# A change to a kernel

A Trainium2 kernel in raw Bass. Each change is traced through the code before it is run; then its result is given, and at the end why.

## The inputs

The reference program's inputs, by name, type and shape:

~~~text
x: float32 [12500, 64]
src: int32 [400000]
dst: int32 [400000]
edge_attr_64: float32 [400000, 64]
edge_type_16: int32 [400000]
L0_gnn_W: float32 [3, 16, 64, 64]
L0_gnn_W_root: float32 [3, 64, 64]
L0_gnn_bias: float32 [3, 64]
L1_gnn_Wf1: float32 [64, 64]
L1_gnn_bf1: float32 [64]
L1_gnn_Wf2: float32 [64, 64]
L1_gnn_bf2: float32 [64]
L1_gnn_Wl: float32 [64, 64]
L1_gnn_bl: float32 [64]
L1_gnn_gamma: float32 [64]
L1_gnn_beta: float32 [64]
~~~

## The kernel

This version passes the check below. Parts that the changes do not touch are left out, as marked.

~~~python
import concourse.bass as bass
from concourse import mybir
from contextlib import ExitStack
P = 128
N, D, R, E = 12500, 64, 16, 400000
LAYERS = 3
EPS = 1e-5
TILES = -(-N // P)
NP = TILES * P
FULL = N // P
REST = N - FULL * P
C = 5
GE = C * P
NG = E // GE
SLOTS = 5
ITERS = NG // SLOTS
# ... lines 17 to 28 left out
BANK = 512
assert NSG % SITER == 0 and BK * C <= BANK and BK <= P and P * C >= NG and (BK - 2) % 16 == 0
assert NG * GE == E and ITERS * SLOTS == NG and NB * GB == NG and TILES % 2 == 0
# ... lines 32 to 35 left out
def gnn_program(nc, x, src, dst, edge_attr, edge_type, w_rel, w_root, bias,
# ... lines 37 to 46 left out
    with ctx:
# ... lines 48 to 72 left out
        ident = sb("ident", [P, P])
        ones = sb("ones", [P, P])
        before = sb("before", [P, P])
# ... lines 76 to 119 left out
        ps = ctx.enter_context(nc.psum_tensor("ps", [P, 8 * BANK], F32))
        def bank(b, width=BANK):
            return ps[:, b * BANK:b * BANK + width]
# ... lines 123 to 162 left out
        onehot_turned = psem("onehot_turned")
        onehot_t_ready = psem("onehot_t_ready")
# ... lines 165 to 197 left out
        with nc.Block() as block:
# ... lines 199 to 219 left out
            def _(dve):
# ... lines 221 to 227 left out
                nc.vector.tensor_scalar(ident[:, :], iota[:, :], part[:, 0:1], None, ALU.is_equal)
# ... lines 229 to 244 left out
        with nc.Block() as block:
            @block.tensor
            def _(pe):
                nc.tensor.matmul(bank(7), ones[0:1, :], base_f[:, 0:BANK], start=True, stop=True)
                nc.tensor.matmul(bank(6, NG - BANK), ones[0:1, :], base_f[:, BANK:NG], start=True, stop=True)
                for k, w in enumerate((wl_t, wf1_t, wf2_t)):
                    ins = nc.tensor.transpose(ps[0:D, 5 * BANK + k * D:5 * BANK + (k + 1) * D], wraw[:, k, :],
                                              ident[0:D, 0:D])
                ins.then_inc(turned, 1)
                n = 0
                for rows_f in (dst_rows, idx_rows):
                    v = rows_f.rearrange("q (b p c) -> q b p c", b=NB, c=C)
                    for b in range(NB):
                        for c in range(C):
                            if n >= 4:
                                pe.wait_ge(untangled, 1 + n - 3)
                            nc.tensor.transpose(bank(n % 4, GB), v[:, b, :, c], ident[0:GB, 0:GB]).then_inc(turned, 1)
                            n += 1
            @block.vector
            def _(dve):
# ... lines 265 to 269 left out
                for to in (norm, idx):
                    v = to[:, :].rearrange("p (b g c) -> p b g c", b=NB, c=C)
                    for b in range(NB):
                        for c in range(C):
                            dve.wait_ge(turned, n + 2)
                            nc.vector.tensor_copy(v[:, b, :, c], bank(n % 4, GB)).then_inc(untangled, 1)
# ... lines 276 to 279 left out
                nc.vector.tensor_tensor(lv[:, 0:BANK, :], dv[:, 0:BANK, :],
                                        bank(7).unsqueeze(2).to_broadcast([P, BANK, C]), ALU.subtract)
                link(dve, nc.vector.tensor_tensor(lv[:, BANK:NG, :], dv[:, BANK:NG, :],
                                                  bank(6, NG - BANK).unsqueeze(2).to_broadcast([P, NG - BANK, C]),
# ... lines 284 to 328 left out
        def count_pass():
            with nc.Block() as block:
                @block.vector
                def _(dve):
# ... lines 333 to 335 left out
                    def body(i, last):
                        for s in range(SLOTS):
                            if s + 1 < SLOTS:
                                operands(i, s + 1)
                            elif not last:
                                operands(i + 1, 0)
                            n = i * SLOTS + s
                            at = cnt[:, bass.ds(window(dve, i, s), W)]
                            dve.wait_ge(sum_ready, n + 1)
                            dve.wait_ge(sum_taken, n + 2)
                            nc.vector.tensor_tensor(at, at, ps[0:R, s * BANK:s * BANK + W], ALU.add).then_inc(sum_taken, 1)
                    dve.sem_inc(sum_taken, 2)
                    operands(0, 0)
                    with dve.Fori(0, ITERS - 1) as i:
                        body(i, False)
                    body(ITERS - 1, True)
                    dve.wait_ge(sum_taken, NG + 2)
                @block.tensor
                def _(pe):
                    with pe.Fori(0, ITERS) as i:
# ... lines 356 to 365 left out
        def gather_rows(block, frm, zero_first=False):
            @block.gpsimd
            def _(pool):
# ... lines 369 to 375 left out
                with pool.Fori(0, ITERS) as i:
# ... lines 377 to 402 left out
        def layer_pass(layer, first_round):
# ... lines 404 to 406 left out
            with nc.Block() as block:
                @block.sync
                def _(sp):
# ... lines 410 to 414 left out
                    with sp.Fori(0, ITERS) as i:
# ... lines 416 to 419 left out
                def _(act):
                    if first_layer:
                        with act.Fori(0, ITERS) as i:
# ... lines 423 to 427 left out
                def _(dve):
                    dve.sem_inc(sum_taken, SLOTS)
                    dve.sem_inc(filled_done, 1)
                    with dve.Fori(0, ITERS) as i:
                        for s in range(SLOTS):
# ... lines 433 to 457 left out
                            if rank:
                                dve.wait_ge(filled_done, n + 1)
                                nc.vector.tensor_tensor(place[:, :, :], bank(6, C * BK).rearrange(
# ... lines 461 to 470 left out
                            if count or rank:
                                dve.wait_ge(filled_done, n + 1)
                                nc.vector.tensor_tensor(filled[:, :], filled[:, :], bank(7, BK),
# ... lines 474 to 477 left out
                def _(pe):
                    with pe.Fori(0, ITERS) as i:
                        for s in range(SLOTS):
                            n = i * SLOTS + s
                            if count or rank:
                                pe.wait_ge(bucket_ready, n + 1)
                                pe.wait_ge(filled_done, n + 1)
                                if rank:
                                    nc.tensor.matmul(bank(6, C * BK), before_b[:, :], bucket_b[:, :, :].rearrange(
                                        "p c b -> p (c b)"), start=True, stop=False)
                                    for c in range(C - 1):
                                        nc.tensor.matmul(bank(6, C * BK)[:, (c + 1) * BK:C * BK].rearrange(
                                            "p (c b) -> p c b", b=BK), ones_b[:, :], bucket_b[:, c:c + 1, :].to_broadcast(
                                            [P, C - 1 - c, BK]), start=False, stop=(c == C - 2))
                                for c in range(C):
                                    ins = nc.tensor.matmul(bank(7, BK), ones_b[:, :], bucket_b[:, c, :],
                                                           start=(c == 0), stop=(c == C - 1))
                                ins.then_inc(bucket_sums, 1)
                            if first_layer:
                                pe.wait_ge(types_ready, n + 1)
                                for c in range(C):
                                    ins = nc.tensor.transpose(ps[0:R, 2 * BANK + c * P:2 * BANK + (c + 1) * P],
                                                              types[:, s, c, :], ident[:, :])
                                ins.then_inc(types_turned, 1)
                                at = cnt[:, bass.ds(window(pe, i, s), W)]
                                pe.wait_ge(types_t_ready, n + 1)
                                for c in range(C):
                                    ins = nc.tensor.matmul(ps[:, BANK + c * W:BANK + (c + 1) * W], types_t[:, c, :], at,
                                                           start=True, stop=True)
                                ins.then_inc(norms_ready, 1)
                            pe.wait_ge(weights_ready, n + 1)
                            pe.wait_ge(gathered[s], i * (16 * C) + 16 * C)
                            pe.wait_ge(sum_taken, n + SLOTS)
                            for c in range(C):
                                ins = nc.tensor.matmul(ps[0:D, 0:W], rows[:, s, c, :], onehot_w[:, s, c, :],
                                                       start=(c == 0), stop=(c == C - 1))
                            ins.then_inc(sum_ready, 1)
            clear_pass_sems()
        def message_pass(windowed):
            with nc.Block() as block:
                @block.sync
                def _(sp):
                    av = edge_attr.rearrange("(g p c) d -> g p (c d)", p=P, c=C)
                    def body(i, first):
                        for s in range(SLOTS):
                            n = i * SLOTS + s
                            if windowed:
                                row = window(sp, i, s)
                            if not first:
                                sp.wait_ge(scattered[s], i * (16 * C))
                            sp.dma_start(attr[:, s, :, :].rearrange("p c d -> p (c d)"),
                                         av[bass.ds(n, 1), :, :].rearrange("o p f -> p (o f)")
                                         ).then_inc(attr_ready[s], 16)
                            if windowed:
                                sp.dma_start(window_in[:, s, :], wxh[bass.ds(row, W), :]).then_inc(window_ready[s], 16)
                            else:
                                sp.dma_start(idx_ring[:, s, :], dst_idx[:, chunk_cols(i, s)]).then_inc(idx_ready[s], 16)
                            sp.dma_start(slot_ring[:, s, :], etf[:, chunk_cols(i, s)].bitcast(I32)
                                         ).then_inc(slots_ready[s], 16)
                    body(0, True)
                    with sp.Fori(1, ITERS) as i:
                        body(i, False)
                    for s in range(SLOTS):
                        sp.wait_ge(scattered[s], ITERS * 16 * C)
                @block.gpsimd
                def _(pool):
                    def gather(i, s):
                        pool.wait_ge(idx_ready[s], i * 16 + 16)
                        nc.gpsimd.sem_inc(pool_go, 1)
                        for c in range(C):
                            nc.gpsimd.indirect_dma_start(
                                out=rows[:, s, c, :], out_offset=None, in_=wxh,
                                in_offset=bass.IndirectOffsetOnAxis(ap=idx_ring[:, s, c:c + 1], axis=0),
                            ).then_inc(gathered[s], 16)
                    with pool.Fori(0, ITERS) as i:
                        if not windowed:
                            for s in range(SLOTS):
                                gather(i, s)
                        for s in range(SLOTS):
                            pool.wait_ge(slots_ready[s], i * 16 + 16)
                            pool.wait_ge(msg_ready, i * SLOTS + s + 2)
                            nc.gpsimd.sem_inc(pool_go, 1)
                            for c in range(C):
                                nc.gpsimd.indirect_dma_start(
                                    out=bucketed, in_=msgs[:, s, c, :], in_offset=None,
                                    out_offset=bass.IndirectOffsetOnAxis(ap=slot_ring[:, s, c:c + 1], axis=0),
                                ).then_inc(scattered[s], 16)
                @block.tensor
                def _(pe):
                    def turn(i, s):
                        pe.wait_ge(attr_ready[s], i * 16 + 16)
                        nc.tensor.sem_inc(pe_go, 1)
                        for c in range(C):
                            ins = nc.tensor.transpose(ps[0:D, 2 * BANK + c * P:2 * BANK + (c + 1) * P],
                                                      attr[:, s, c, :], ident[:, :])
                        ins.then_inc(attr_turned, 1)
                    def turn_onehot(i, s):
                        if windowed:
                            pe.wait_ge(onehot_made, i * SLOTS + s + 1)
                            nc.tensor.sem_inc(pe_go, 1)
                            for c in range(C):
                                ins = nc.tensor.transpose(ps[0:W, 6 * BANK + c * P:6 * BANK + (c + 1) * P],
                                                          onehot[:, s, c, :], ident[:, :])
                            ins.then_inc(onehot_turned, 1)
                    def hidden(i, s):
                        pe.wait_ge(attr_t_ready, i * SLOTS + s + 1)
                        nc.tensor.sem_inc(pe_go, 1)
                        nc.tensor.matmul(ps[0:D, 4 * BANK:5 * BANK], wf1_t[:, :], attr_t[:, 0:BANK],
                                         start=True, stop=True)
                        nc.tensor.matmul(ps[0:D, 5 * BANK:4 * BANK + GE], wf1_t[:, :], attr_t[:, BANK:GE],
                                         start=True, stop=True).then_inc(hid_ready, 1)
                    def spread_window(i, s):
                        if windowed:
                            pe.wait_ge(onehot_t_ready, i * SLOTS + s + 1)
                            pe.wait_ge(window_ready[s], i * 16 + 16)
                            pe.wait_ge(wrows_ready, i * SLOTS + s + 1)
                            for c in range(C):
                                ins = nc.tensor.matmul(ps[:, c * D:(c + 1) * D], onehot_t[:, c * P:(c + 1) * P],
                                                       window_in[:, s, :], start=True, stop=True)
                            ins.then_inc(wrows_made, 1)
                    def filt(i, s):
                        pe.wait_ge(hid_t_ready, i * SLOTS + s + 1)
                        pe.wait_ge(msg_ready, i * SLOTS + s + 1)
                        for c in range(C):
                            ins = nc.tensor.matmul(ps[:, BANK + c * D:BANK + (c + 1) * D], hid_t[:, c * P:(c + 1) * P],
                                                   wf2_t[:, :], start=True, stop=True)
                        ins.then_inc(filt_ready, 1)
                    def body(i, last):
                        for s in range(SLOTS):
                            hidden(i, s)
                            spread_window(i, s)
                            if s + 1 < SLOTS:
                                turn(i, s + 1)
                                turn_onehot(i, s + 1)
                            elif not last:
# ... lines 613 to 621 stand in the diff
                def _(act):
                    act.sem_inc(wrows_ready, 1)
                    with act.Fori(0, ITERS) as i:
                        for s in range(SLOTS):
                            n = i * SLOTS + s
                            act.wait_ge(attr_turned, n + 1)
                            nc.scalar.copy(attr_t[:, :], ps[0:D, 2 * BANK:2 * BANK + GE]).then_inc(attr_t_ready, 1)
                            if windowed:
                                act.wait_ge(onehot_turned, n + 1)
                                nc.scalar.copy(onehot_t[:, :], ps[0:W, 6 * BANK:6 * BANK + GE]
                                               ).then_inc(onehot_t_ready, 1)
                            act.wait_ge(hid_ready, n + 1)
                            nc.scalar.activation(hid_t[0:D, :], ps[0:D, 4 * BANK:4 * BANK + GE], ACT.Silu,
                                                 bias=bf1_sb[:, 0:1]).then_inc(hid_t_ready, 1)
                            if windowed:
                                act.wait_ge(wrows_made, n + 1)
                                nc.scalar.copy(rows[:, s].rearrange("p c d -> p (c d)"), ps[:, 0:C * D]
                                               ).then_inc(wrows_ready, 1)
                @block.vector
                def _(dve):
                    def window_onehot(i, s):
                        if windowed:
                            make_onehot(i, s, False).then_inc(onehot_made, 1)
                    def body(i, first, last):
                        for s in range(SLOTS):
                            n = i * SLOTS + s
                            if s + 1 < SLOTS:
                                window_onehot(i, s + 1)
                            elif not last:
                                window_onehot(i + 1, 0)
                            nc.vector.tensor_scalar(lo_i[:, s, :], idx[:, chunk_cols(i, s)], 4, P - 1,
                                                    ALU.logical_shift_right, ALU.bitwise_and).then_inc(lo_made, 1)
                            if not first:
                                dve.wait_ge(scattered[s], i * (16 * C))
                            dve.wait_ge(lo_made, n + 1)
                            nc.vector.tensor_copy(msgs[:, s, :, D], lo_i[:, s, :])
                            dve.wait_ge(filt_ready, n + 1)
                            if windowed:
                                dve.wait_ge(wrows_ready, n + 2)
                            else:
                                dve.wait_ge(gathered[s], i * (16 * C) + 16 * C)
                            nc.vector.tensor_tensor(msgs[:, s, :, 0:D], ps[:, BANK:BANK + C * D].rearrange(
                                "p (c d) -> p c d", c=C), rows[:, s], ALU.mult).then_inc(msg_ready, 1)
                    dve.sem_inc(msg_ready, 1)
                    window_onehot(0, 0)
                    body(0, True, False)
                    with dve.Fori(1, ITERS - 1) as i:
                        body(i, False, False)
                    body(ITERS - 1, False, True)
            clear_pass_sems()
        def bucket_plan():
            flat = x1[:, :, :].rearrange("p t d -> p (t d)")
            thr = flat[:, 0:C]
            reach = flat[:, C:C + C * BK].rearrange("p (c b) -> p c b", c=C)
            at = C + C * BK
            whole = flat[:, at:at + BK]
            floor_c = flat[0:BK, at + BK:at + BK + 1]
            groups_c = flat[0:BK, at + BK + 1:at + BK + 2]
            last_c = flat[0:BK, at + BK + 2:at + BK + 3]
            groups_w = flat[0:BK, at + 2 * BK:at + 2 * BK + P]
            at += 2 * BK + P
            part_thr = flat[:, at:at + 1]
            at += 1
            giota_i = flat[0:BK, at:at + NSG].bitcast(I32)
            giota = flat[0:BK, at + NSG:at + 2 * NSG]
            begun = flat[0:BK, at + 2 * NSG:at + 3 * NSG]
            planned = sem("planned")
            with nc.Block() as block:
                @block.gpsimd
                def _(pool):
                    nc.gpsimd.iota(giota_i, pattern=[[1, NSG]], base=0, channel_multiplier=0).then_inc(iota_done, 1)
                @block.vector
                def _(dve):
                    link(dve, nc.vector.tensor_scalar(thr, iota[:, 0:C], float(GE), float(GE), ALU.mult, ALU.add))
                    link(dve, nc.vector.tensor_scalar(part_thr, part[:, :], float(GE * C), None,
                                                      ALU.mult))
                    link(dve, nc.vector.tensor_scalar(thr, thr, part_thr, None, ALU.add))
                    link(dve, nc.vector.tensor_tensor(reach, filled[:, :].unsqueeze(1).to_broadcast([P, C, BK]),
                                                      thr.unsqueeze(2).to_broadcast([P, C, BK]), ALU.is_ge))
                    link(dve, nc.vector.tensor_reduce(whole, reach.rearrange("p c b -> p b c"), axis=AX.X, op=ALU.add))
# ... lines 702 to 733 left out
        def bucket_pass():
            with nc.Block() as block:
                @block.sync
                def _(sp):
                    bv = bucketed.rearrange("(g p c) f -> g p (c f)", p=P, c=C)
                    with sp.Fori(0, NSG // SITER) as i:
# ... lines 740 to 746 left out
                def _(pe):
                    with pe.Fori(0, NSG // SITER) as i:
# ... lines 749 to 755 left out
                def _(dve):
# ... lines 757 to 761 left out
                    def body(i, last):
                        for s in range(SITER):
                            if s + 1 < SITER:
                                place_onehot(i, s + 1)
                            elif not last:
                                place_onehot(i + 1, 0)
                            n = i * SITER + s
                            node = dve.value_load(base_s[0:1, bass.ds(n, 1)], min_val=0, max_val=NP - P)
                            at = agg[:, bass.ds(node, P)]
                            dve.wait_ge(sum_ready, n + 1)
                            dve.wait_ge(sum_taken, n + SITER)
                            nc.vector.tensor_tensor(at, at, ps[0:D, s * BANK:s * BANK + P], ALU.add).then_inc(sum_taken, 1)
                    dve.sem_inc(sum_taken, SITER)
                    place_onehot(0, 0)
                    with dve.Fori(0, NSG // SITER - 1) as i:
                        body(i, False)
                    body(NSG // SITER - 1, True)
# ... lines 779 to 794 left out
        def further_rounds(one_pass):
            with nc.If(if_missed()):
                nc.all_engine_barrier()
                load_windows(dst_missed, base_missed, 0)
                with nc.Fori(0, ROUNDS) as _k:
# ... lines 800 to 825 left out
        def build(layer, centred):
            rel = layer < LAYERS
            last = 2
# ... lines 829 to 836 left out
            with nc.Block() as block:
                @block.scalar
                def _(act):
                    act.sem_inc(evac_s, 2)
                    with act.Fori(0, TILES // 2) as i:
                        for k in range(2):
# ... lines 843 to 851 left out
                            if rel:
                                act.wait_ge(tile_prod, t + 1)
                                act.wait_ge(tile_stored[k], i * 16 + 16)
                                nc.scalar.copy(rel_out[:, k, BANK:2 * BANK],
                                               bank(2 * k + 1)).then_inc(evac_s, 1)
                @block.vector
                def _(dve):
# ... lines 859 to 861 left out
                    with dve.Fori(0, TILES // 2) as i:
                        for k in range(2):
# ... lines 864 to 871 left out
                            nc.vector.tensor_copy(rel_out[:, k, 0:min(width, BANK)],
                                                  bank(2 * k, min(width, BANK)))
# ... lines 874 to 880 left out
                def _(pe):
                    ahead = 2 if centred else 0
                    with pe.Fori(0, TILES // 2) as i:
                        for k in range(2):
                            t = i * 2 + k
                            if centred:
                                pe.wait_ge(tile_in, t + 1)
                                nc.tensor.sem_inc(pe_go, 1)
                                nc.tensor.transpose(ps[0:D, (6 + k) * BANK:(6 + k) * BANK + P], rows_in[:, k, :],
                                                    ident[:, :]).then_inc(tile_turned, 1)
                            pe.wait_ge(tile_feat, t + 1 + ahead)
                            pe.wait_ge(evac_v, t + 1)
                            if rel:
                                pe.wait_ge(evac_s, t + 1)
                                for b in range(2):
                                    nc.tensor.matmul(bank(2 * k + b), feat[0:D, k, :],
# ... lines 897 to 900 left out
                            else:
                                nc.tensor.matmul(bank(2 * k, D), feat[:, k, :], wl_t[:, :],
                                                 start=True, stop=True).then_inc(tile_prod, 1)
                @block.sync
                def _(sp):
                    for k in range(2):
                        sp.sem_inc(tile_stored[k], 16)
                    with sp.Fori(0, TILES // 2) as i:
# ... lines 909 to 918 left out
        def rows_of_agg(to, plus):
            with nc.Block() as block:
                @block.scalar
                def _(act):
                    with act.Fori(0, TILES // 2) as i:
# ... lines 924 to 928 left out
                def _(pe):
                    with pe.Fori(0, TILES // 2) as i:
                        for k in range(2):
# ... lines 932 to 934 left out
                            nc.tensor.transpose(bank(k, D), feat[0:D, k, :], ident[0:D, 0:D]).then_inc(tile_turned, 1)
                @block.vector
                def _(dve):
                    dve.sem_inc(evac_v, 2)
                    with dve.Fori(0, TILES // 2) as i:
                        for k in range(2):
# ... lines 941 to 943 left out
                            if plus is None:
                                ins = nc.vector.tensor_copy(dst_ap, bank(k, D))
                            else:
                                ins = nc.vector.tensor_tensor(dst_ap, plus[:, bass.ds(t, 1), :].rearrange(
                                    "p o d -> p (o d)"), bank(k, D), ALU.add)
# ... lines 949 to 1028 left out
~~~

## The check

Each version is built for the chip and then run in the instruction-level simulator with its race detector on. The run must end, and the outputs must be finite and agree with the reference within bounds. A version can fail by a data race, a semaphore race, a deadlock, NaN or inf, wrong values, a read of memory that it has not written, or a refusal by the build. The simulator fills memory that was never written with NaN and refuses most reads of bytes that still belong to an earlier tile.

## Change 1, to the kernel above

~~~diff
--- before.py
+++ after.py
@@ -613,9 +613,14 @@
                                 turn(i + 1, 0)
                                 turn_onehot(i + 1, 0)
                             filt(i, s)
+                    def dense(n):
+                        for _ in range(n):
+                            nc.tensor.matmul(bank(7)[:, P:2 * P], ident[:, :], ident[:, :], start=True, stop=True)
                     turn(0, 0)
                     turn_onehot(0, 0)
-                    with pe.Fori(0, ITERS - 1) as i:
+                    body(0, False)
+                    dense(32)
+                    with pe.Fori(1, ITERS - 1) as i:
                         body(i, False)
                     body(ITERS - 1, True)
                 @block.scalar
~~~

### Trace

1. The single hunk, in the TensorE stream of `message_pass`:
- It adds `dense(n)`: n matmuls of `ident` by `ident` into `bank(7)[:, P:2 * P]`, each with `start=True, stop=True`, with no wait and no increment.
- It peels `body(0, False)` off the loop, calls `dense(32)` after it, and starts the loop at `pe.Fori(1, ITERS - 1)`.
- Touched: PSUM bank 7, `ident`, and the PE trip count. No semaphore or buffer is new.

2. Trip count. GE = 640, NG = 625, ITERS = 125. Before: trips 0 to 123 in the loop, then `body(124, True)`. After: trip 0 static, trips 1 to 123 in the loop, then trip 124. The DVE stream in the same block uses `dve.Fori(1, ITERS - 1)` with this same start and end meaning. Every increment on `attr_turned`, `onehot_turned`, `hid_ready`, `wrows_made` and `filt_ready` still totals 625, so no wait count moves.

3. Operands. The output is PSUM columns 7·512 + 128 = 3712 to 3839, 128 partitions, 128 fp32 columns, inside one bank. Both inputs are `ident[:, :]`, 128×128 in SBUF, written by `nc.vector.tensor_scalar(ident[:, :], iota[:, :], part[:, 0:1], None, ALU.is_equal)` in an early block. TensorE may read SBUF and write PSUM, so the instruction is legal.

4. Who else uses bank 7 in this block? `turn_onehot` writes `ps[0:W, 6 * BANK + c * P:6 * BANK + (c + 1) * P]` for c = 0 to 4. The columns are 3072, 3200, 3328, 3456 and 3584, each 128 wide. Chunk c = 4 covers 3584 to 3711, which is columns 0 to 127 of bank 7. ScalarE reads it with `nc.scalar.copy(onehot_t[:, :], ps[0:W, 6 * BANK:6 * BANK + GE])`, columns 3072 to 3711. So in the windowed pass ScalarE reads bank 7 from partition 0.

5. Do the bytes overlap? `dense` starts at 3712 and the copy ends at 3711, so no byte is shared. `start=True` clears written-bits over the bank, not data, and nothing accumulates in bank 7 in this block, so the one-hot values survive the flag. The bank itself is shared. The Trainium skill, PSUM — Partial Sum Buffer, states that two engines on one bank and quadrant at once collide even at disjoint columns, and that guards must be by bank, not by address. `dense` writes all four quadrants. The value of W is left out, but `0:W` includes quadrant 0 for any W.

6. Is the ScalarE read ordered before `dense`? The last slot of the peeled trip, s = 4, n = 4, issues:
- `hidden(0, 4)`, which waits `attr_t_ready >= 5`;
- `spread_window(0, 4)`, which waits `onehot_t_ready >= 5`;
- `turn(1, 0)`, which brings `attr_turned` to 6;
- `turn_onehot(1, 0)`, which brings `onehot_turned` to 6;
- `filt(0, 4)`, which waits `hid_t_ready >= 5` and `msg_ready >= 5`;
- then 32 `dense` matmuls.

ScalarE for n = 5 waits `attr_turned >= 6`, copies, waits `onehot_turned >= 6`, then copies columns 3072 to 3711 and raises `onehot_t_ready` to 6. The PE wait for that value is `pe.wait_ge(onehot_t_ready, i * SLOTS + s + 1)` in `spread_window(1, 0)`, which comes after `dense`. The highest ScalarE event PE has seen before `dense` is `hid_t_ready` = 5, which precedes the n = 5 copies. `msg_ready >= 5` stands for message 3 and `wrows_ready` = 5, earlier still.

7. Is it ordered the other way? The copy waits only on `onehot_turned`, raised by a transpose issued before `dense`, and `dense` increments nothing. ScalarE reaches the n = 5 copy after its n = 4 `rows` copy and the `attr_t` copy, just as PE passes `filt(0, 4)`. The bank 7 read and the 32 bank 7 writes are unordered in both directions.

8. How do the ordinary writes to that bank stay safe? For a middle trip, `turn_onehot` for n + 1 follows `spread_window` for n, which has waited `onehot_t_ready >= n + 1`, so the earlier copy has finished. At trip 124, s = 4, no turn follows. `dense` sits outside that window, after a turn and before the matching wait.

9. Remaining places. With `windowed` false, neither `turn_onehot` nor the copy exists and bank 7 has no other user in the block. The calls of `message_pass` are left out; the printed windowed branch is where the conflict lies. `dense` has no wait, so it cannot deadlock, and its product is never read, so no output value depends on it.

10. Weighing. Counts, operands and values hold. One fault remains: the TensorE writes to bank 7 after `filt(0, 4)` against the ScalarE read of bank 7 for n = 5, with no semaphore between them on any schedule. It is met at the end of the first trip of the first windowed pass. The forecast is a PSUM bank conflict reported as a data race.

Verdict before the run: it fails with a data race (chance of passing: 10 in 100).

### Result

The version failed with a data race.

~~~text
PsumBankConflict: PSUM bank conflict (core 0): Activation READ(ps) and the earlier PE WRITE(ps) both use PSUM bank 7, partitions 0-31, and nothing orders them: the earlier instruction is PE instruction #29585 and engine Activation is only synchronized with PE instructions through #29575.
Prior Instruction I-7006 :  PE Matmult out=[dt.float32@ps_set+3712:[[4096, 128], [1, 128]]] in=[dt.float32@ident_set:[[128, 128], [1, 128]], dt.float32@ident_set:[[128, 128], [1, 128]]] start_tensor_calc=True stop_tensor_calc=True tile_size=(128, 128) tile_position=(0, 0) 
Current Instruction I-7398 : ACT TensorCopy wait:S[onehot_turned]>=R[Activation_tmp_7393] out=[dt.float32@onehot_t_set:[[640, 64], [1, 640]]] in=[dt.float32@ps_set+3072:[[4096, 64], [1, 640]]]  update:S[onehot_t_ready]++1
~~~

## Trying a fix

Steps 6 to 8 found this fault. The PE Matmult at `ps_set+3712` is `dense`, and the ACT TensorCopy from `ps_set+3072` over 64 partitions is the n = 5 one-hot copy. PE #29585 lies past #29575, the last that Activation is synchronized with. A wait for that copy must stand before `dense`.

~~~diff
--- before.py
+++ after.py
@@ -620,4 +620,6 @@
                     turn_onehot(0, 0)
                     body(0, False)
+                    if windowed:
+                        pe.wait_ge(onehot_t_ready, SLOTS + 1)
                     dense(32)
                     with pe.Fori(1, ITERS - 1) as i:
~~~

Count 6 of `onehot_t_ready` comes from the n = 5 copy, so that read ends before `dense`. The n = 6 copy waits `onehot_turned` >= 7, raised by a transpose queued after `dense`. No deadlock follows: `attr_turned` and `onehot_turned` are already 6, and `hidden(0, 4)` and `spread_window(0, 4)` have released ScalarE from n = 4. No count changes. The remaining risk is a second fault of the peeled trip, which the printed lines do not show. Chance of passing: 93 in 100.

The patched version passed the check.

The run confirms the wait as a cure, though the patched version was not run on a chip. The wait need not be a new one: `dense` could also move behind the wait in `spread_window(1, 0)`, before `turn_onehot(1, 1)`, if that part of trip 1 were peeled off the loop too. The patch keeps all 32 matmuls and gives up their overlap with the n = 5 copy. The message names no trip; n = 5 follows from the waits.

## Why change 1 failed

The Trainium skill, PSUM — Partial Sum Buffer, gives the rule: two engines must be ordered per bank and 32-partition quadrant, even at disjoint columns. Before the change, each transpose into bank 7 after the block's first followed the `onehot_t_ready` wait for the previous copy, and the last transpose of each group carried the `onehot_turned` increment that released the next.

On a chip (not run), an overlap in time would raise `PSUM_COLLISION` and can corrupt `onehot_t`.

The trace in hindsight. Steps 4 to 7 decided it, and their finding holds: step 4 placed chunk c = 4 in bank 7, and steps 6 and 7 found no order in either direction.

Step 5 left W open and argued from quadrant 0; the message shows 64 partitions read. Step 9 left open whether a windowed pass is called; the result shows that one runs. The timing in step 7, "just as PE passes `filt(0, 4)`", was a guess, and the finding does not depend on it. The patched version supplies the missing order with the count 6 that step 6 named.

To carry over. When matmuls without waits or increments are added into PSUM columns that look free, convert every other engine's PSUM range in that block into banks, including ranges wider than 512 columns that spill into the next bank. Where a bank and a 32-partition quadrant are shared, check that semaphores order the new writes against every access of the other engine. Without semaphores of their own, the new writes must come after the wait for the previous read and before the increment that releases the next read.
